# A change to a kernel

A Trainium2 kernel in Tile. Each change is traced through the code before it is run; then its result is given, and at the end why.

## The inputs

The reference program's inputs, by name, type and shape:

~~~text
x: float32 [4, 1024, 256]
ctx_1024: float32 [4, 77, 256]
L0_xattn_Wq: float32 [256, 1024]
L0_xattn_bq: float32 [1024]
L0_xattn_Wk: float32 [256, 1024]
L0_xattn_bk: float32 [1024]
L0_xattn_Wv: float32 [256, 1024]
L0_xattn_bv: float32 [1024]
L0_xattn_Wo: float32 [1024, 256]
L0_xattn_bo: float32 [256]
L0_xattn_gamma: float32 [256]
L0_xattn_beta: float32 [256]
L0_ffn_Wg: float32 [256, 32]
L0_ffn_W1: float32 [32, 256, 128]
L0_ffn_W2: float32 [32, 128, 256]
L0_ffn_W3: float32 [32, 256, 128]
L0_ffn_Ws1: float32 [256, 256]
L0_ffn_Ws2: float32 [256, 256]
L0_ffn_Ws3: float32 [256, 256]
~~~

## The kernel

This version passes the check below. Parts that the changes do not touch are left out, as marked.

~~~python
from contextlib import ExitStack, contextmanager
import concourse.bass as bass
import concourse.tile as tile
from concourse import mybir
from concourse.bass import ds
from concourse.masks import make_identity, make_upper_triangular
from concourse._compat import with_exitstack
F32 = mybir.dt.float32
I32 = mybir.dt.int32
U32 = mybir.dt.uint32
AF = mybir.ActivationFunctionType
ALU = mybir.AluOpType
AX = mybir.AxisListType
P = 128
NE = 32
NOSYNC = mybir.DependencyInfo(mybir.DependencyClass.NoSync, mybir.DependencyReason.DATA)
SYNC = mybir.DependencyInfo(mybir.DependencyClass.Sync, mybir.DependencyReason.DATA)
TOPK = 4
LINES = 33
PLACES = LINES * P
AUX = 16
@with_exitstack
# ... lines 23 to 45 left out
):
    nc = tc.nc
    T, D = x.shape
    B, SK, _ = cx.shape
    HD = Wq.shape[1]
    NH, DH = 16, 64
    NM = HD // P
    KC = D // P
    TB = 512
    NB = T // TB
    NC = TB // P
    HS = Ws1.shape[1]
    H = W1.shape[2]
    CAP = 4 * T * TOPK // NE
    NJ = T * TOPK // P + NE
    NA, BA = 64, 6
    NM_ = T * TOPK // P
    RG = 8
    assert BA * TB * TOPK - NE * (P - 1) > (NA - 1) * P
    ROW = D + AUX
    IDX, CODE, WGT, OFF = D, D + TOPK, D + 2 * TOPK, D + 3 * TOPK
    NK = NC * TOPK
    KEYS = NH * SK
    KT = (KEYS + P - 1) // P
    GROUPS = ((0, 6), (6, 11), (11, 16))
    const = ctx.enter_context(tc.tile_pool(name="const", bufs=1))
    dram = ctx.enter_context(tc.tile_pool(name="dram", bufs=1, space=bass.MemoryType.DRAM))
    ps = ctx.enter_context(tc.tile_pool(name="ps", bufs=8, space=bass.MemoryType.PSUM))
    xr = dram.tile([NE * PLACES + P, ROW], F32, tag="xr", name="xr")
    ys = dram.tile([T * TOPK + NJ * P, D], F32, tag="ys", name="ys")
    def bank(name):
        return ps.tile([P, 512], F32, tag="bank", name=name)
    ident = const.tile([P, P], F32, name="ident")
    make_identity(nc, ident)
    tri = const.tile([P, P], F32, name="tri")
    make_upper_triangular(nc, tri, diag=False)
    ones = const.tile([P, P], F32, name="ones")
    nc.gpsimd.memset(ones, 1.0)
    tri_in = const.tile([NE, NE], F32, name="tri_in")
    make_upper_triangular(nc, tri_in, diag=True)
    neg_half = const.tile([P, NC], F32, name="neg_half")
    nc.gpsimd.memset(neg_half, -0.5)
    iota_e = const.tile([P, NE], F32, name="iota_e")
    nc.gpsimd.iota(iota_e, [[1, NE]], base=0, channel_multiplier=0, allow_small_or_imprecise_dtypes=True)
    iota_j = const.tile([P, NJ], F32, name="iota_j")
    nc.gpsimd.iota(iota_j, [[1, NJ]], base=0, channel_multiplier=0, allow_small_or_imprecise_dtypes=True)
    iota_c = const.tile([P, T * TOPK // P], F32, name="iota_c")
# ... lines 93 to 99 left out
    iota_p = const.tile([P, 1], F32, name="iota_p")
    nc.gpsimd.iota(iota_p, [[0, 1]], base=0, channel_multiplier=1, allow_small_or_imprecise_dtypes=True)
    first_e = const.tile([NE, 1], F32, name="first_e")
# ... lines 103 to 109 left out
    y0 = [const.tile([P, NC, D], F32, name=f"y0_{b}") for b in range(NB)]
# ... lines 111 to 114 left out
    behind = const.tile([P, NJ], F32, name="behind")
# ... lines 116 to 122 left out
    xnd = dram.tile([NB, P, KC, TB], F32, tag="xnd", name="xnd")
    scatters, early, sents = [], [], []
    late_stack, att_stack, bw_stack = ExitStack(), ExitStack(), ExitStack()
    shx = ctx.enter_context(tc.tile_pool(name="shx", bufs=1))
    rt = ctx.enter_context(tc.tile_pool(name="rt", bufs=3, side="right"))
    sm = ctx.enter_context(tc.tile_pool(name="sm", bufs=4, side="right"))
    late = late_stack.enter_context(tc.tile_pool(name="late", bufs=1, side="right"))
    bw = bw_stack.enter_context(tc.tile_pool(name="bw", bufs=1, reuse_waits="tile"))
    gamma_b = late.tile([P, D], F32, name="gamma_b")
    beta_b = late.tile([P, D], F32, name="beta_b")
    wg = late.tile([P, KC, NE], F32, name="wg")
    EW = KC * 2 * H + D
    SEQ = KC * KEYS + KT * D
    we = bw.tile([P, NE * EW], F32, name="we")
# ... lines 137 to 140 left out
    def load_experts(e0, e1, part):
        if part < 4:
            k, i = part // 2, part % 2
            src = (W1, W3)[i][e0:e1, k * P : (k + 1) * P, :].rearrange("e p h -> p e h")
            nc.sync.dma_start(experts[:, e0:e1, (2 * k + i) * H : (2 * k + i + 1) * H], src)
        else:
            nc.sync.dma_start(experts[:, e0:e1, KC * 2 * H :], W2[e0:e1].rearrange("e h d -> h e d"))
    parts, e0 = {}, 0
    for b in range(B):
# ... lines 150 to 155 left out
    def load(blk):
        nc.sync.dma_start(y0[blk], x[blk * TB : (blk + 1) * TB, :].rearrange("(c p) d -> p c d", p=P))
        return y0[blk]
    def halves(b, k):
        f = KC * HD // 2 // k
        return [y0[b + i].rearrange("p c d -> p (c d)").rearrange("p (k f) -> p k f", f=f) for i in range(2)]
    with tc.tile_pool(name="prep", bufs=1) as prep:
        c_sb = prep.tile([P, NM, D], F32, tag="cw", name="c_sb")[:SK, :B, :]
        nc.sync.dma_start(c_sb, cx.rearrange("b s d -> s b d"))
        wv = halves(1, 1)
        for k in range(KC):
            nc.scalar.dma_start(wv[k][:, 0, :], Wv[k * P : (k + 1) * P, :])
        bv_s = prep.tile([P, NM], F32, name="bv_s")
        nc.sync.dma_start(bv_s, bv.rearrange("o (m p) -> p (o m)", p=P))
        bk_s = prep.tile([P, NM], F32, name="bk_s")
        nc.scalar.dma_start(bk_s, bk)
        bq_s = prep.tile([P, NM], F32, name="bq_s")
        nc.scalar.dma_start(bq_s, bq)
        bo_s = prep.tile([P, KC], F32, name="bo_s")
        nc.sync.dma_start(bo_s, bo.rearrange("(k p) -> p k", p=P))
        wo = halves(3, NM // 2)
        for i in range(2):
            nc.sync.dma_start(wo[i], Wo[i * HD // 2 : (i + 1) * HD // 2, :].rearrange("(m p) f -> p m f", p=P))
        wk = halves(5, 1)
        for k in range(KC):
            nc.scalar.dma_start(wk[k][:, 0, :], Wk[k * P : (k + 1) * P, :])
        xt_0 = load(0)
        wq = prep.tile([P, KC, HD], F32, name="wq")
        nc.sync.dma_start(wq, Wq.rearrange("(k p) f -> p k f", p=P))
        nc.scalar.dma_start(beta_b, beta.partition_broadcast(P))
        nc.scalar.dma_start(gamma_b, gamma.partition_broadcast(P))
        nc.scalar.dma_start(wg, Wg.rearrange("(k p) e -> p k e", p=P))
        cT = prep.tile([P, KC, B * SK], F32, name="cT")
# ... lines 189 to 195 left out
        def headed(w, bias, name):
            dst = prep.tile([P, NM, B * SK], F32, tag="kv", name=name)
# ... lines 198 to 214 left out
        vT = headed(wv, bv_s, "vT")
        def products(left, right, name):
            for m in range(NM):
                for k in range(KC):
                    for j in range(2):
# ... lines 220 to 222 left out
                        nc.tensor.matmul(
                            pm[:, : B * SK],
                            left[m // 4][r, m % 4, k * P : (k + 1) * P],
                            right[r, m, :],
                            start=True,
# ... lines 228 to 252 left out
        wqT = prep.tile([P, NM, D], F32, tag="cw", name="wqT")
# ... lines 254 to 275 left out
    wkp = att_stack.enter_context(tc.tile_pool(name="wkp", bufs=2))
    lt2 = late_stack.enter_context(tc.tile_pool(name="late2", bufs=1, side="right"))
    runs = {}
    @contextmanager
    def as_written():
        block = nc.cur_bb.bb
        if block is not runs.get(None):
            runs.clear()
            runs[None] = block
        n0 = len(block.instructions)
        yield
        assert nc.cur_bb.bb is block
        kinds = {i.name: "row" for i in scatters} | {i.name: "result" for i in sents}
        for i in block.instructions[n0:]:
            kind = kinds.get(i.name)
            before, run, of = runs.get(i.engine, ([], [], None))
            if kind is None or kind != of:
                before, run = run, []
            for name in before:
                tc.add_manual_dep(i, name, NOSYNC, reason="as written")
            runs[i.engine] = before, run + [i.name], kind
    def rstd_of(mv, eps, name):
        ve = sm.tile([P, NC], F32, tag="ve", name=f"ve_{name}")
        nc.gpsimd.tensor_scalar_add(ve, mv[:, :, 1], eps)
        rs = sm.tile([P, NC], F32, tag="rs", name=f"rs_{name}")
        nc.gpsimd.tensor_tensor(rs, ve, neg_half, ALU.pow)
        return rs
    def stats(mv, c, src, name):
        st = sm.tile([P, nc.vector.BN_STATS_DIM], F32, tag="st", name=f"st_{name}")
        nc.vector.bn_stats(st, src)
        nc.vector.bn_aggr(mv[:, c, :], st)
    def shift(mv, rs, name):
        sh = sm.tile([P, NC], F32, tag="sh", name=f"sh_{name}")
        nc.vector.scalar_tensor_tensor(sh, mv[:, :, 0], -1.0, rs, ALU.mult, ALU.mult)
        return sh
    def normal(dst, src, rs, sh, c):
        nc.scalar.activation(dst, src, AF.Identity, bias=sh[:, c : c + 1], scale=rs[:, c : c + 1])
    def means(name):
        return sm.tile([P, NC, 2], F32, tag="mv", name=f"mv_{name}", bufs=6)
    xts, qbs, qTs, mvs, probs, sums, pTs, xns, xnTs, lgs, ohs, tops, rows, hTs, pfs = ({} for _ in range(15))
    xts[0] = xt_0
    cums = {0: late.tile([P, NC, NE], F32, tag="cum", name="cum_0", bufs=2)}
    nc.gpsimd.memset(cums[0][:, 0, :], 0.0)
    NT = NB * NC
    sxs, sgs = {}, {}
    ws13 = shx.tile([P, KC, 2, HS], F32, name="ws13")
    ws2 = shx.tile([P, HS // P, D], F32, name="ws2")
    def measure_in(blk):
        mvs[blk, 1] = means(f"1_{blk}")
        for c in range(NC):
            stats(mvs[blk, 1], c, xts[blk][:, c, :], f"1_{blk}_{c}")
    def scale_in(blk):
        mv = mvs.pop((blk, 1))
        mvs[blk, 1] = mv, rstd_of(mv, 1e-5, f"1_{blk}")
    def norm_in(blk):
        xt = xts[blk]
        mv, rs = mvs.pop((blk, 1))
        sh = shift(mv, rs, f"1_{blk}")
        qb = late.tile([P, NC, D], F32, tag="qb", name=f"qb_{blk}", bufs=3)
        for c in range(NC):
            normal(qb[:, c, :], xt[:, c, :], rs, sh, c)
        qbs[blk] = qb
        mvs[blk] = means(f"2_{blk}")
    def keep(blk, c0, c1):
        for c in range(c0, c1):
            nc.vector.tensor_tensor(y0[blk][:, c, :], xts[blk][:, c, :], beta_b, ALU.add)
    def turn_in(blk):
        qb = qbs[blk]
        qT = wkp.tile([P, KC, TB], F32, tag="qT", name=f"qT_{blk}")
        for k in range(KC):
            pt = bank(f"pqT_{blk}_{k}")
            for c in range(NC):
                nc.tensor.transpose(pt[:, c * P : (c + 1) * P], qb[:, c, k * P : (k + 1) * P], ident)
            nc.scalar.copy(qT[:, k, :], pt)
        qTs[blk] = qT
    def bias_in(blk):
        nc.gpsimd.memset(qTs[blk][0:1, 0, :], 1.0)
    def scores(t, g):
        b, blk, o = t * P // (T // B), t // NC, t % NC * P
        h0, h1 = GROUPS[g]
        if g == 0:
            p = wkp.tile([P, NH, SK], F32, tag="p", name=f"p_{t}")
            su = sm.tile([P, NH], F32, tag="su", name=f"su_{t}", bufs=2)
            mx = sm.tile([P, NH], F32, tag="mx", name=f"mx_{t}", bufs=2)
# ... lines 360 to 373 left out
    def soften(t, g, sv):
        h0, h1 = GROUPS[g]
        su, mx = sums[t]
        for h in range(h0, h1):
            nc.scalar.activation(
                probs[t][:, h, :],
                sv[:, h - h0, :],
                AF.Exp,
                bias=mx[:, h : h + 1],
                accum_out=su[:, h : h + 1],
            )
    def invert(t):
        su, _ = sums[t]
        nc.vector.reciprocal(su, su)
    def divide(t):
        p, (su, _) = probs[t], sums.pop(t)
        for h0, h1 in GROUPS:
            nc.gpsimd.tensor_tensor(
                p[:, h0:h1, :],
                p[:, h0:h1, :],
                su[:, h0:h1].unsqueeze(2).to_broadcast([P, h1 - h0, SK]),
                ALU.mult,
            )
    def turn_p(t, i):
        p = probs[t].rearrange("p h s -> p (h s)")
        if i == 0:
            pTs[t] = wkp.tile([P, KT, P], F32, tag="pT", name=f"pT_{t}")
# ... lines 401 to 417 left out
    def output(t):
        b = t * P // (T // B)
        pT = pTs.pop(t)
        po = bank(f"po_{t}")
        for i in range(KT):
            n = min(P, KEYS - i * P)
            nc.tensor.matmul(
                po[:, :D], pT[:n, i, :], vo[b][:n, i, :], start=(i == 0), stop=(i == KT - 1)
            )
        return po
    def residual(t, po):
        blk, c = t // NC, t % NC
        qb = qbs[blk]
        nc.vector.tensor_tensor(qb[:, c, :], po[:, :D], qb[:, c, :], ALU.add)
        stats(mvs[blk], c, qb[:, c, :], f"2_{t}")
    def measure_out(blk, c0, c1):
        mv = mvs[blk]
        ve = sm.tile([P, NC], F32, tag="ve", name=f"ve_2_{blk}_{c0}")
        nc.gpsimd.tensor_scalar_add(ve[:, c0:c1], mv[:, c0:c1, 1], 1e-3)
        if c0 == 0:
            mvs[blk, 2] = sm.tile([P, NC], F32, tag="rs2", name=f"rs_2_{blk}", bufs=2)
        nc.gpsimd.tensor_tensor(mvs[blk, 2][:, c0:c1], ve[:, c0:c1], neg_half[:, c0:c1], ALU.pow)
    def settle(blk, c):
        y, qb = y0[blk], qbs[blk]
        mv, rs = mvs[blk], mvs[blk, 2]
        if c == 0:
            mvs[blk, 3] = means(f"3_{blk}")
        nc.vector.scalar_tensor_tensor(
            qb[:, c, :], qb[:, c, :], mv[:, c, 0:1], gamma_b, ALU.subtract, ALU.mult
        )
        nc.vector.scalar_tensor_tensor(
            y[:, c, :], qb[:, c, :], rs[:, c : c + 1], y[:, c, :], ALU.mult, ALU.add
        )
        stats(mvs[blk, 3], c, y[:, c, :], f"3_{blk}_{c}")
        if c == NC - 1:
            qbs.pop(blk), mvs.pop(blk), mvs.pop((blk, 2))
    def measure_ffn(blk):
        mv = mvs.pop((blk, 3))
        mvs[blk, 3] = mv, rstd_of(mv, 1e-5, f"3_{blk}")
    def norm_ffn(blk):
        y = y0[blk]
        mv3, rs3 = mvs.pop((blk, 3))
        sh = shift(mv3, rs3, f"3_{blk}")
        xn = rt.tile([P, NC, ROW], F32, tag="xn", name=f"xn_{blk}")
        for c in range(NC):
            normal(xn[:, c, :D], y[:, c, :], rs3, sh, c)
        xns[blk] = xn
    def turn_ffn(blk):
        xn = xns[blk]
        xnT = lt2.tile([P, KC, TB], F32, tag="xnT", name=f"xnT_{blk}", bufs=2)
# ... lines 468 to 472 left out
        if blk < NB - 2:
            nc.sync.dma_start(xnd[blk], xnT)
        else:
            sxs[blk] = xnT
        xnTs[blk] = xnT
    def gate(blk):
# ... lines 479 to 491 left out
    def turn_gate(blk):
        pr = sm.tile([P, NC, NE], F32, tag="pr", name=f"pr_{blk}", bufs=2)
        flat = pr.rearrange("p c e -> p (c e)")
        nc.scalar.copy(flat, lgs.pop(blk)[:, :P])
        lt = bank(f"lt_{blk}")
        nc.tensor.transpose(lt[:, :P], flat, ident)
        lgs[blk] = lt, pr
    def chances(blk):
        lt, pr = lgs.pop(blk)
        lv = lt[:, : NC * NE].rearrange("p (c e) -> p c e", e=NE)
        mx = sm.tile([P, NC], F32, tag="rmx", name=f"rmx_{blk}", bufs=2)
        nc.vector.tensor_reduce(mx, lv, AX.X, ALU.max)
        nc.vector.tensor_tensor(pr, lv, mx.unsqueeze(2).to_broadcast([P, NC, NE]), ALU.subtract)
        lgs[blk] = pr
    def powers(blk):
        nc.scalar.activation(lgs[blk], lgs[blk], AF.Exp)
    def choose(blk):
        pr = lgs.pop(blk)
        su = sm.tile([P, NC], F32, tag="rsu", name=f"rsu_{blk}", bufs=2)
        top = sm.tile([P, NC, 8], F32, tag="top", name=f"top_{blk}", bufs=2)
        ti = sm.tile([P, NC, 8], U32, tag="ti", name=f"ti_{blk}", bufs=2)
        for c in range(NC):
            nc.vector.max(top[:, c, :], pr[:, c, :])
            nc.vector.max_index(ti[:, c, :], top[:, c, :], pr[:, c, :])
        nc.vector.tensor_reduce(su, pr, AX.X, ALU.add)
        nc.vector.reciprocal(su, su)
        wt = sm.tile([P, NC, TOPK], F32, tag="wt", name=f"wt_{blk}", bufs=2)
        nc.vector.tensor_tensor(
            wt, top[:, :, :TOPK], su.unsqueeze(2).to_broadcast([P, NC, TOPK]), ALU.mult
        )
        idx = sm.tile([P, NK], F32, tag="idx", name=f"idx_{blk}", bufs=2)
        nc.vector.tensor_copy(idx.rearrange("p (c k) -> p c k", k=TOPK), ti[:, :, :TOPK])
        tops[blk] = wt, idx
    def mark(blk):
        _, idx = tops[blk]
        oh = lt2.tile([P, NK, NE], F32, tag="oh", name=f"oh_{blk}")
        nc.vector.tensor_tensor(
            oh,
            iota_e.unsqueeze(1).to_broadcast([P, NK, NE]),
            idx.unsqueeze(2).to_broadcast([P, NK, NE]),
            ALU.is_equal,
        )
        mask = sm.tile([P, NC, NE], F32, tag="mask", name=f"mask_{blk}", bufs=2)
        nc.vector.tensor_reduce(mask, oh.rearrange("p (c k) e -> p c e k", k=TOPK), AX.X, ALU.add)
        cums[blk + 1] = late.tile([P, NC, NE], F32, tag="cum", name=f"cum_{blk + 1}", bufs=2)
        for c in range(NC):
            to = cums[blk][:, c + 1, :] if c < NC - 1 else cums[blk + 1][:, 0, :]
            nc.vector.tensor_tensor(to, cums[blk][:, c, :], mask[:, c, :], ALU.add)
        ohs[blk] = oh, mask
    def count(blk):
        _, mask = ohs[blk]
        pf = bank(f"pf_{blk}")
        for w, m in ((tri, mask), (ones, cums.pop(blk))):
            nc.tensor.matmul(
                pf[:, : NC * NE], w, m.rearrange("p c e -> p (c e)"), start=(w is tri), stop=(w is ones)
            )
        pfs[blk] = pf
    def place(blk):
        oh, _ = ohs.pop(blk)
        (wt, idx), xn = tops.pop(blk), xns[blk]
        pos = sm.tile([P, NK], F32, tag="pos", name=f"pos_{blk}", bufs=2)
        pf = pfs.pop(blk)
        fours = [a.rearrange("p (c k) -> p c k", k=TOPK) for a in (idx, iota_c[:, blk * NK : (blk + 1) * NK], pos)]
        nc.gpsimd.tensor_copy(xn[:, :, IDX : IDX + TOPK], fours[0])
        nc.gpsimd.tensor_copy(xn[:, :, CODE : CODE + TOPK], fours[1])
        nc.gpsimd.memset(xn[:, :, OFF:], 0.0)
        oh4 = oh.rearrange("p (c k) e -> p c k e", k=TOPK)
        nc.vector.tensor_tensor(
            oh4,
            oh4,
            pf[:, : NC * NE].rearrange("p (c e) -> p c e", e=NE).unsqueeze(2).to_broadcast([P, NC, TOPK, NE]),
            ALU.mult,
        )
        nc.vector.tensor_reduce(pos, oh, AX.X, ALU.add)
        row = sm.tile([P, NK], I32, tag="row", name=f"row_{blk}", bufs=2)
        nc.vector.scalar_tensor_tensor(row, idx, float(PLACES), pos, ALU.mult, ALU.add)
        nc.vector.scalar_tensor_tensor(
            xn[:, :, WGT : WGT + TOPK], fours[2], float(CAP), wt, ALU.is_lt, ALU.mult
        )
        rows[blk] = row
    def send(blk, i0, i1):
        row, xn = rows[blk], xns[blk]
        for i in range(i0, i1):
            c = i // TOPK
            sct = nc.gpsimd.indirect_dma_start(
                out=xr,
                out_offset=bass.IndirectOffsetOnAxis(ap=row[:, i : i + 1], axis=0),
                in_=xn[:, c, :],
                in_offset=None,
            )
            tc.declare_no_dep(sct.ins, group="rows", reason="distinct rows")
            tc.add_to_no_dep_group("rows", sct.ins)
            scatters.append(sct.ins)
            if blk < BA:
                early.append(sct.ins)
            else:
                tc.declare_no_dep(sct.ins, group="firsts", reason="distinct rows")
                tc.add_to_no_dep_group("lates", sct.ins)
    def fetch_shared(blk, engine):
        sxs[blk] = sxp.tile([P, KC, TB], F32, tag="sx", name=f"sx_{blk}")
        engine.dma_start(sxs[blk], xnd[blk])
    def shared_in(blk, f, act):
        if f == 0:
            hTs[blk] = hs.tile([P, HS // P, TB], F32, tag="hT", name=f"hT_{blk}")
        xnT = sxs[blk]
        ph = [bank(f"ph{i}_{blk}_{f}") for i in range(2)]
        for i in range(2):
            for k in range(KC):
                nc.tensor.matmul(
                    ph[i],
                    ws13[:, k, i, f * P : (f + 1) * P],
                    xnT[:, k, :],
                    start=(k == 0),
                    stop=(k == KC - 1),
                )
        sg = hs.tile([P, TB], F32, tag="sg", name=f"sg_{blk}_{f}", bufs=2)
        nc.scalar.activation(sg, ph[0], act, scale=0.5 if act == AF.Tanh else 1.0)
        sgs[blk, f] = sg, ph, act
    def shared_mid(blk, f):
        sg, ph, act = sgs.pop((blk, f))
        if act == AF.Silu:
            nc.vector.tensor_tensor(hTs[blk][:, f, :], ph[1], sg, ALU.mult)
        else:
            nc.vector.scalar_tensor_tensor(sg, sg, 1.0, ph[0], ALU.add, ALU.mult)
            nc.vector.scalar_tensor_tensor(hTs[blk][:, f, :], sg, 0.5, ph[1], ALU.mult, ALU.mult)
    def shared_out(blk):
        hT = hTs[blk]
        for c2 in range(NC // 2):
            pz = bank(f"pz_{blk}_{c2}")
            for c in range(2):
                for f in range(HS // P):
                    nc.tensor.matmul(
                        pz[:, c * D : (c + 1) * D],
                        hT[:, f, (2 * c2 + c) * P : (2 * c2 + c + 1) * P],
                        ws2[:, f, :],
                        start=(f == 0),
                        stop=(f == HS // P - 1),
                    )
            sgs[blk, 2 + c2] = pz
    def shared_add(blk, then=None):
        for c2 in range(NC // 2):
            pz = sgs.pop((blk, 2 + c2))
            yv = y0[blk][:, 2 * c2 : 2 * c2 + 2, :].rearrange("p c d -> p (c d)")
            nc.vector.tensor_tensor(yv, pz, yv, ALU.add)
            if then:
                then(2 * blk + c2)
    measure_in(0)
    scale_in(0)
    norm_in(0)
    turn_in(0)
    bias_in(0)
    keep(0, 0, NC)
    xts[1] = load(1)
    with as_written():
        for t in range(NT):
            blk, c = t // NC, t % NC
            ffn, old = blk - 1, blk - 2
            ahead = blk + 1 < NB
            if c == 0 and blk + 2 < NB:
                xts[blk + 2] = load(blk + 2)
            if t == 0:
                nc.sync.dma_start(xr[NE * PLACES :, :], none)
                nc.sync.dma_start(
                    xr[: NE * PLACES, :].rearrange("(e q) r -> q e r", q=PLACES)[:P],
                    none.unsqueeze(1).to_broadcast([P, NE, ROW]),
                )
            if t == 18:
                nc.sync.dma_start(ws13[:, :, 0, :], Ws1.rearrange("(k p) f -> p k f", p=P))
                nc.sync.dma_start(ws13[:, :, 1, :], Ws3.rearrange("(k p) f -> p k f", p=P))
                nc.sync.dma_start(ws2, Ws2.rearrange("(k p) f -> p k f", p=P))
            if t in parts:
                load_experts(*parts[t])
            if c == 1 and ahead:
                scale_in(blk + 1)
            if c == 1 and ffn >= 0:
                measure_out(ffn, 2, 4)
            if c == 3 and ahead:
                bias_in(blk + 1)
            if c == 3:
                measure_out(blk, 0, 2)
            if c == 3 and ffn >= 0:
                measure_ffn(ffn)
            if c == 1 and old >= 0:
                gate(old)
            if c == 3 and old >= 0:
                count(old)
            sv = [scores(t, g) for g in range(2)]
            if c == 1 and old >= 0:
                turn_gate(old)
                chances(old)
            soften(t, 0, sv[0])
            if c == 1 and old >= 0:
                powers(old)
            soften(t, 1, sv[1])
            sv.append(scores(t, 2))
            if t >= 1:
                for i in range(3):
                    turn_p(t - 1, i)
            soften(t, 2, sv[2])
            if c == 0 and old >= 0:
                turn_ffn(old)
            if c == 2 and ahead:
                turn_in(blk + 1)
            if c == 0 and ahead:
                measure_in(blk + 1)
            if c == 1 and old >= 0:
                choose(old)
            if c == 2 and old >= 0:
                mark(old)
            if c == 3 and old >= 0:
                place(old)
            invert(t)
            divide(t)
            if c == 1 and ahead:
                norm_in(blk + 1)
            if c == 3 and ffn >= 0:
                norm_ffn(ffn)
            if c == 3:
                settle(blk, 0)
            elif ffn >= 0:
                settle(ffn, c + 1)
            if c >= 2 and ahead:
                keep(blk + 1, 2 * c - 4, 2 * c - 2)
            if t >= 11:
                b11, c11 = divmod(t - 11, NC)
                send(b11, c11 * TOPK, (c11 + 1) * TOPK)
            if t >= 1:
                residual(t - 1, output(t - 1))
        z, y = NB - 1, NB - 2
        assert BA == y
        msum_a = sm.tile([P, NE], F32, tag="msum_a", name="msum_a", bufs=1)
        nc.vector.tensor_copy(msum_a, cums[BA][:, 0, :])
        left = [(y - 1, i) for i in range(NK)]
        def sends(n):
            for blk, i in left[:n]:
                send(blk, i, i + 1)
            del left[:n]
        del left[:4]
        measure_out(z, 2, 3)
        settle(z, 1)
        sends(3)
        turn_ffn(y)
        for i in range(3):
            turn_p(NT - 1, i)
        settle(z, 2)
        residual(NT - 1, output(NT - 1))
        measure_out(z, 3, 4)
        gate(y)
        turn_gate(y)
        chances(y)
        powers(y)
        settle(z, 3)
        sends(2)
        measure_ffn(z)
    att_stack.close()
    hs_stack = ExitStack()
    hs = hs_stack.enter_context(tc.tile_pool(name="hs", bufs=1))
    tb = hs_stack.enter_context(tc.tile_pool(name="tb", bufs=1))
    tabs = {}
    e_col = tb.tile([NE, P], F32, name="e_col")
    k_a = tb.tile([NE, 1], F32, name="k_a")
    def tables(which, pairs, n):
        def small(name, dt=F32):
            return tb.tile([NE, 1], dt, tag=f"{name}_{which}", name=f"{name}_{which}")
        def wide(name, p=NE, dt=F32):
            return tb.tile([p, n], dt, tag=f"{name}_{which}" if p != NE else name, name=f"{name}_{which}")
        first = which == "a"
        p_cnt = bank(f"p_cnt_{which}")
        nc.tensor.matmul(p_cnt[:NE, 0:1], pairs, ones[:, 0:1], start=True, stop=True)
        cnt = small("cnt")
        nc.vector.tensor_copy(cnt, p_cnt[:NE, 0:1])
        n_up = small("n_up", I32)
        nc.vector.tensor_scalar_add(n_up, cnt, 0.0 if first else float(P - 1))
        n_sh = small("n_sh", I32)
        nc.vector.tensor_single_scalar(n_sh, n_up, 7, op=ALU.logical_shift_right)
        nt = small("nt")
        nc.vector.tensor_copy(nt, n_sh)
        if first:
            nc.vector.tensor_scalar(e_col, ones[:NE, :], iota_p[:NE, :], None, ALU.mult)
        else:
            nc.vector.tensor_tensor(nt, nt, k_a, ALU.subtract)
            most = small("most")
            nc.vector.tensor_scalar(most, cnt, -float(P), 0.0, ALU.add, ALU.max)
        yield
        p_end = bank(f"p_end_{which}")
        nc.tensor.matmul(p_end[:NE, 0:1], tri_in, nt, start=True, stop=True)
        end, start = small("end"), small("start")
        nc.vector.tensor_copy(end, p_end[:NE, 0:1])
        nc.vector.tensor_tensor(start, end, nt, ALU.subtract)
        if first:
            nc.vector.tensor_scalar(start, start, float(NA), None, ALU.min)
            nc.vector.tensor_scalar(end, end, float(NA), None, ALU.min)
            nc.vector.tensor_tensor(k_a, end, start, ALU.subtract)
            base = start
        else:
            base = small("base")
            nc.vector.tensor_tensor(base, start, k_a, ALU.subtract)
        yield
        oj, t1, t2 = wide("oj"), wide("t1"), wide("t2")
        nc.vector.tensor_scalar(oj, iota_j[:NE, :n], start, None, ALU.is_ge)
        nc.vector.tensor_scalar(t1, iota_j[:NE, :n], end, None, ALU.is_ge)
        nc.vector.tensor_tensor(oj, oj, t1, ALU.subtract)
        nc.vector.tensor_scalar(t2, iota_j[:NE, :n], base, float(P), ALU.subtract, ALU.mult)
        if not first:
            nc.vector.tensor_copy(t1, t2)
            nc.vector.tensor_scalar(t2, t2, most, None, ALU.min)
            nc.vector.tensor_tensor(t1, t1, t2, ALU.subtract)
            nc.vector.tensor_tensor(t1, t1, oj, ALU.mult)
        nc.vector.scalar_tensor_tensor(t2, t2, first_e, oj, ALU.add, ALU.mult)
        yield
        p_r = bank(f"p_r_{which}")
        nc.tensor.matmul(p_r[0:1, :n], ones[:NE, 0:1], t2, start=True, stop=True)
        p_e = bank(f"p_e_{which}")
        nc.tensor.matmul(p_e[:, :n], e_col, oj, start=True, stop=True)
        r_tab, e_tab = wide("r_tab", 1, I32), wide("e_tab", 1, I32)
        nc.vector.tensor_scalar_add(r_tab, p_r[0:1, :n], float(NE * PLACES))
        e_all, again = wide("e_all", P), None
        nc.vector.tensor_copy(e_all, p_e[:, :n])
        nc.vector.tensor_copy(e_tab, e_all[0:1, :])
        if not first:
            p_lo = bank(f"p_lo_{which}")
            nc.tensor.matmul(p_lo[:, :n], ones[:NE, :], t1, start=True, stop=True)
            again = wide("again", P)
            nc.vector.tensor_scalar(again, p_lo[:, :n], iota_p, None, ALU.is_gt)
        tabs[which] = r_tab, e_tab, e_all, again
        if not first:
            p_n = bank("p_n")
            nc.tensor.matmul(p_n[0:1, 0:1], nt, ones[:NE, 0:1], start=True, stop=True)
            n_i = tb.tile([1, 1], I32, name="n_i")
            nc.vector.tensor_scalar(n_i, p_n[0:1, 0:1], float(RG - 1 + NA - NM_), 0.0, ALU.add, ALU.max)
            n_more = tb.tile([1, 1], I32, name="n_more")
            nc.vector.tensor_single_scalar(n_more, n_i, 3, op=ALU.logical_shift_right)
            tabs["more"] = n_more
        yield
    with as_written():
        for part in range(5):
            load_experts(*parts[NT + 1 + part])
        ta = tables("a", msum_a, NA)
        choose(y)
        shared_in(y, 0, AF.Tanh)
        norm_ffn(z)
        mark(y)
        sends(7)
        shared_mid(y, 0)
        next(ta)
        shared_in(y, 1, AF.Tanh)
        turn_ffn(z)
        count(y)
        gate(z)
        next(ta)
        place(y)
        assert not left
        left += [(y, i) for i in range(NK)]
        turn_gate(z)
        chances(z)
        powers(z)
        next(ta)
        shared_mid(y, 1)
        shared_out(y)
        next(ta)
        choose(z)
        shared_in(z, 0, AF.Silu)
        mark(z)
        count(z)
        msum_z = sm.tile([P, NE], F32, tag="msum_z", name="msum_z", bufs=1)
        nc.vector.tensor_copy(msum_z, cums[NB][:, 0, :])
        tz = tables("z", msum_z, NJ - NA)
        sends(5)
        shared_mid(z, 0)
        place(z)
        left += [(z, i) for i in range(NK)]
        shared_in(z, 1, AF.Silu)
        shared_add(y)
        shared_mid(z, 1)
        sends(11)
        shared_out(z)
        shared_add(z)
    late_stack.close()
    sxp = ctx.enter_context(tc.tile_pool(name="sxp", bufs=3, side="right"))
    def registers(table, j0, engine, most):
        _, vals = nc.values_load_multi_w_load_instructions(
            table[0:1, j0 : j0 + RG],
            engines=[engine],
            min_val=0,
            max_val=most,
            skip_runtime_bounds_check_because="whole numbers by their making",
        )
        return vals
    bp_stack = ExitStack()
    bp = bp_stack.enter_context(tc.tile_pool(name="bp", bufs=2, reuse_waits="tile"))
    ev, groups = [], {}
    def table(j):
        return (*tabs["a"], j) if j < NA else (*tabs["z"], j - NA)
    def fetch(j):
        g = bp.tile([P, RG, ROW], F32, tag="g", name=f"g_{j}")
        r_tab, e_tab, _, _, jt = table(j)
        for i, r in enumerate(registers(r_tab, jt, mybir.EngineType.SP, NE * PLACES)):
            got = nc.sync.dma_start(g[:, i, :], xr[ds(r, P), :])
            for x in early if j < NA else scatters:
                tc.add_manual_dep(got.ins, x.name, SYNC, reason="reads what was scattered")
            if j < NA:
                tc.declare_no_dep(got.ins, group="lates", reason="distinct rows")
                tc.add_to_no_dep_group("firsts", got.ins)
        ev.extend(registers(e_tab, jt, mybir.EngineType.PE, NE - 1))
        groups[j // RG] = [g]
    def find(j, step):
        n = groups[j // RG]
        g = n[0]
        _, _, e_all, again, jt = table(j)
        if step == 0:
            eq = bp.tile([P, RG, TOPK], F32, tag="eq", name=f"eq_{j}")
            nc.vector.tensor_tensor(
                eq,
                g[:, :, IDX : IDX + TOPK],
                e_all[:, jt : jt + RG].unsqueeze(2).to_broadcast([P, RG, TOPK]),
                ALU.is_equal,
            )
            n += [eq, None]
            if again is not None:
                none_ = bp.tile([P, RG], F32, tag="none_", name=f"none_{j}")
                nc.vector.tensor_tensor(none_, g[:, :, OFF], again[:, jt : jt + RG], ALU.max)
                n[2] = none_
        elif step == 1:
            cw = bp.tile([P, RG, 2, TOPK], F32, tag="cw", name=f"cw_{j}")
            nc.vector.tensor_tensor(
                cw,
                g[:, :, CODE : CODE + 2 * TOPK].rearrange("p g (i k) -> p g i k", k=TOPK),
                n[1].unsqueeze(2).to_broadcast([P, RG, 2, TOPK]),
                ALU.mult,
            )
            own = bp.tile([P, RG, 2], F32, tag="own", name=f"own_{j}")
            nc.vector.tensor_reduce(own, cw, AX.X, ALU.add)
            n.append(own)
        else:
            place_ = bp.tile([P, RG], I32, tag="place", name=f"place_{j}")
            if n[2] is None:
                nc.vector.tensor_copy(place_, n[3][:, :, 0])
            else:
                far = bp.tile([P, RG], F32, tag="far", name=f"far_{j}")
                nc.vector.tensor_tensor(far, behind[:, j : j + RG], n[3][:, :, 0], ALU.subtract)
                nc.vector.tensor_tensor(far, far, n[2], ALU.mult)
                nc.vector.tensor_tensor(place_, n[3][:, :, 0], far, ALU.add)
            n.append(place_)
    def expert_in(j, _):
        g = groups[j // RG][0]
        pt = bank(f"pgT_{j}")
        for k in range(KC):
            nc.tensor.transpose(pt[:, k * P : (k + 1) * P], g[:, j % RG, k * P : (k + 1) * P], ident)
        gT = bp.tile([P, KC, P], F32, tag="gT", name=f"gT_{j}")
        nc.vector.tensor_copy(gT.rearrange("p k t -> p (k t)"), pt[:, :D])
        return gT
    def expert_mid(j, gT):
        ph = bank(f"peh_{j}")
        for k in range(KC):
            nc.tensor.matmul(
                ph[:, : 2 * H],
                gT[:, k, :],
                we[:, ds(ev[j] * EW + k * 2 * H, 2 * H)],
                start=(k == 0),
                stop=(k == KC - 1),
            )
        h = bp.tile([P, H], F32, tag="h", name=f"h_{j}")
        nc.scalar.activation(h, ph[:, :H], AF.Silu)
        nc.vector.tensor_tensor(h, ph[:, H : 2 * H], h, ALU.mult)
        return h
    def expert_turn(j, h):
        pt = bank(f"phT_{j}")
        nc.tensor.transpose(pt[:, :P], h, ident)
        hT = bp.tile([P, P], F32, tag="ehT", name=f"ehT_{j}")
        nc.scalar.copy(hT, pt[:, :P])
        return hT
    def expert_out(j, hT):
        py = bank(f"py_{j}")
        nc.tensor.matmul(py[:, :D], hT, we[:, ds(ev[j] * EW + KC * 2 * H, D)], start=True, stop=True)
        y = bp.tile([P, D], F32, tag="y", name=f"y_{j}", bufs=6)
        own, place_ = groups[j // RG][3:]
        i = j % RG
        nc.vector.tensor_scalar(y, py[:, :D], own[:, i, 1:2], None, ALU.mult)
        sent = nc.gpsimd.indirect_dma_start(
            out=ys,
            out_offset=bass.IndirectOffsetOnAxis(ap=place_[:, i : i + 1], axis=0),
            in_=y,
            in_offset=None,
        )
        tc.declare_no_dep(sent.ins, group="results", reason="distinct places")
        tc.add_to_no_dep_group("results", sent.ins)
        sents.append(sent.ins)
    steps = [expert_in, expert_mid, expert_turn, expert_out]
    made = {}
    with as_written():
        fetch(0)
        for j in range(NM_ + len(steps)):
            if j % RG == 1 and j + RG - 1 <= NM_:
                fetch(j + RG - 1)
            if j in (4 * RG + 4, 5 * RG + 4, 6 * RG + 4):
                fetch_shared(j // RG - 4, nc.sync)
            for i, step in enumerate(steps):
                jj = j - i
                if 0 <= jj < NM_:
                    made[jj, i + 1] = step(jj, made.pop((jj, i), None))
            if j % 3 == 0:
                sends(1)
            if j in (2, 5, 8, 11):
                next(tz)
            if j < NM_ and j % RG in (0, 1, 2):
                find(j // RG * RG, j % RG)
            if j == NM_ - 2 * RG:
                more = {
                    e: nc.values_load(
                        tabs["more"],
                        engines=[e],
                        min_val=0,
                        max_val=(NJ - NM_) // RG,
                        skip_runtime_bounds_check_because="at most as many tiles as are laid out",
                    )
                    for e in mybir.ALL_ENGINES
                }
                tc.switch_hint(more, (NJ - NM_) // RG + 1, label="more")
            if j == NM_:
                shared_in(0, 0, AF.Silu)
            if j == NM_ + 1:
                shared_mid(0, 0)
                shared_in(0, 1, AF.Silu)
            if j == NM_ + 2:
                shared_mid(0, 1)
                fetch_shared(3, nc.scalar)
    ahead = groups[NM_ // RG][0]
    for n in tc.Switch(more, (NJ - NM_) // RG + 1, hint="more"):
        end = NM_ + n * RG
        groups.clear(), made.clear()
        groups[NM_ // RG] = [ahead]
        del ev[NM_ + RG :]
        with as_written():
            for j in range(NM_, end + len(steps)):
                if j % RG == 1 and j + RG - 1 < end:
                    fetch(j + RG - 1)
                for i, step in enumerate(steps):
                    jj = j - i
                    if NM_ <= jj < end:
                        made[jj, i + 1] = step(jj, made.pop((jj, i), None))
                if j < end and j % RG in (0, 1, 2):
                    find(j // RG * RG, j % RG)
                if j == end:
                    shared_out(0)
                if j == end + 1:
                    shared_add(0)
    bp_stack.close()
    hs_stack.close()
    bw_stack.close()
    hs = ctx.enter_context(tc.tile_pool(name="hs2", bufs=2))
    tl = ctx.enter_context(tc.tile_pool(name="tl", bufs=8))
    HC = NC // 2
    ysk = ys[: T * TOPK, :].rearrange("(b c p k) d -> b p c k d", c=HC, p=P, k=TOPK)
    def gather(hb):
        blk, c0 = hb // 2, hb % 2 * HC
        g = tl.tile([P, HC, TOPK, D], F32, tag="gy", name=f"gy_{hb}")
        got = nc.sync.dma_start(g, ysk[hb])
        for x in sents:
            tc.add_manual_dep(got.ins, x.name, SYNC, reason="reads what was scattered")
        return hb, g
    def gathered(hb, g):
        blk, c0 = hb // 2, hb % 2 * HC
        y = y0[blk][:, c0 : c0 + HC, :]
        nc.vector.tensor_tensor(g[:, :, :2, :], g[:, :, :2, :], g[:, :, 2:, :], ALU.add)
        nc.vector.tensor_tensor(y, y, g[:, :, 0, :], ALU.add)
        nc.vector.tensor_tensor(y, y, g[:, :, 1, :], ALU.add)
    def store(hb):
        blk, c0 = hb // 2, hb % 2 * HC
        r0 = hb * HC * P
        nc.scalar.dma_start(
            out[r0 : r0 + HC * P, :].rearrange("(c p) d -> p c d", p=P), y0[blk][:, c0 : c0 + HC, :]
        )
    NS = NB - 2
    order = [*range(2 * NS, 2 * NB), *range(2 * NS)]
    adding = [[], [0, 1, 2, 3], [4, 5, 6], [7, 8, 9], [10, 11, 12], [13, 14, 15]]
    with as_written():
        come = [gather(hb) for hb in order[:8]]
        def add(i):
            gathered(*come[i])
            if i + 8 < 2 * NB:
                come.append(gather(order[i + 8]))
        shared_in(1, 0, AF.Silu)
        shared_in(1, 1, AF.Silu)
        shared_mid(1, 0)
        for blk in range(1, NS):
            todo = list(adding[blk])
            last = blk == NS - 1
            if blk + 3 < NS:
                fetch_shared(blk + 3, nc.scalar)
            for i in todo[:1]:
                add(i)
            shared_mid(blk, 1)
            for i in adding[blk - 1]:
                store(order[i])
            if last:
                store(order[todo[0]])
            if not last:
                shared_in(blk + 1, 0, AF.Silu)
            shared_out(blk)
            for i in todo[1:2]:
                add(i)
            if not last:
                shared_mid(blk + 1, 0)
                shared_in(blk + 1, 1, AF.Silu)
            for i in todo[2:]:
                add(i)
            shared_add(blk, store if last else None)
_OUT = ((4, 1024, 256), "float32")
def kernel(**inputs):
    import numpy as _np
    import concourse.bacc as _bacc
    import concourse.tile as _tile
    from concourse import mybir as _mybir
    from concourse.bass_utils import run_bass_kernel_spmd as _run
    given = {k: _np.asarray(a) for k, a in inputs.items()}
    att, ffn = "L0_xattn_", "L0_ffn_"
    def columns(a):
        return a.reshape(-1, P).T
    laid = {
        "x": given["x"].reshape(-1, given["x"].shape[-1]),
        "ctx": given["ctx_1024"],
        "Wq": given[att + "Wq"],
        "bq": columns(given[att + "bq"]),
        "Wk": given[att + "Wk"],
        "bk": columns(given[att + "bk"]),
        "Wv": given[att + "Wv"],
        "bv": given[att + "bv"].reshape(1, -1),
        "Wo": given[att + "Wo"],
        "bo": given[att + "bo"],
        "gamma": given[att + "gamma"],
        "beta": given[att + "beta"],
        "Wg": given[ffn + "Wg"],
        "W1": given[ffn + "W1"],
        "W2": given[ffn + "W2"],
        "W3": given[ffn + "W3"],
        "Ws1": given[ffn + "Ws1"],
        "Ws2": given[ffn + "Ws2"],
        "Ws3": given[ffn + "Ws3"],
    }
    nc = _bacc.Bacc("TRN2", target_bir_lowering=False, num_devices=1)
    arrays, args = {}, []
    for name, a in laid.items():
        a = _np.ascontiguousarray(a)
        arrays[f"in_{name}"] = a
        args.append(nc.dram_tensor(f"in_{name}", a.shape, _mybir.dt.from_np(a.dtype), kind="ExternalInput").ap())
    shape, dtype = _OUT
    o = nc.dram_tensor(
        "out_0", (shape[0] * shape[1], shape[2]), _mybir.dt.from_np(_np.dtype(dtype)), kind="ExternalOutput"
    )
    args.append(o.ap())
    with _tile.TileContext(nc) as tc:
        kernel_body(tc, *args)
    r = _run(nc, [arrays], core_ids=[0])
    return r.results[0]["out_0"].reshape(shape)
~~~

## The check

Each version is built for the chip and then run in the instruction-level simulator with its race detector on. The run must end, and the outputs must be finite and agree with the reference within bounds. A version can fail by a data race, a semaphore race, a deadlock, NaN or inf, wrong values, a read of memory that it has not written, or a refusal by the build. The simulator fills memory that was never written with NaN and refuses most reads of bytes that still belong to an earlier tile. Tile gives a tile its slot at its first write; tiles of one tag take their slots in the order in which the code first writes them, while other ready work may be reordered; a deadlock over slots is found when the kernel is built.

## Change 1, to the kernel above

~~~diff
--- before.py
+++ after.py
@@ -717,6 +717,9 @@
                 send(b11, c11 * TOPK, (c11 + 1) * TOPK)
             if t >= 1:
                 residual(t - 1, output(t - 1))
+        sxs[0] = late.tile([P, NC, D], F32, tag="qb", name="sx_0", bufs=3)
+        sxs[0] = sxs[0].rearrange("p c d -> p (c d)").rearrange("p (k t) -> p k t", k=KC)
+        nc.sync.dma_start(sxs[0], xnd[0])
         z, y = NB - 1, NB - 2
         assert BA == y
         msum_a = sm.tile([P, NE], F32, tag="msum_a", name="msum_a", bufs=1)
@@ -847,23 +850,30 @@
         powers(z)
         next(ta)
         shared_mid(y, 1)
+        shared_in(0, 0, AF.Silu)
+        choose(z)
         shared_out(y)
         next(ta)
-        choose(z)
-        shared_in(z, 0, AF.Silu)
         mark(z)
+        shared_mid(0, 0)
+        shared_in(0, 1, AF.Silu)
         count(z)
         msum_z = sm.tile([P, NE], F32, tag="msum_z", name="msum_z", bufs=1)
         nc.vector.tensor_copy(msum_z, cums[NB][:, 0, :])
         tz = tables("z", msum_z, NJ - NA)
-        sends(5)
-        shared_mid(z, 0)
+        sends(12)
         place(z)
         left += [(z, i) for i in range(NK)]
+        shared_mid(0, 1)
+        shared_in(z, 0, AF.Silu)
+        shared_add(y)
+        shared_out(0)
+        shared_mid(z, 0)
         shared_in(z, 1, AF.Silu)
-        shared_add(y)
+        shared_add(0)
         shared_mid(z, 1)
-        sends(11)
+        sends(20)
+        assert not left
         shared_out(z)
         shared_add(z)
     late_stack.close()
@@ -984,13 +994,11 @@
             if j % RG == 1 and j + RG - 1 <= NM_:
                 fetch(j + RG - 1)
             if j in (4 * RG + 4, 5 * RG + 4, 6 * RG + 4):
-                fetch_shared(j // RG - 4, nc.sync)
+                fetch_shared(j // RG - 3, nc.sync)
             for i, step in enumerate(steps):
                 jj = j - i
                 if 0 <= jj < NM_:
                     made[jj, i + 1] = step(jj, made.pop((jj, i), None))
-            if j % 3 == 0:
-                sends(1)
             if j in (2, 5, 8, 11):
                 next(tz)
             if j < NM_ and j % RG in (0, 1, 2):
@@ -1008,13 +1016,13 @@
                 }
                 tc.switch_hint(more, (NJ - NM_) // RG + 1, label="more")
             if j == NM_:
-                shared_in(0, 0, AF.Silu)
+                shared_in(1, 0, AF.Silu)
             if j == NM_ + 1:
-                shared_mid(0, 0)
-                shared_in(0, 1, AF.Silu)
+                shared_mid(1, 0)
+                shared_in(1, 1, AF.Silu)
             if j == NM_ + 2:
-                shared_mid(0, 1)
-                fetch_shared(3, nc.scalar)
+                shared_mid(1, 1)
+                fetch_shared(4, nc.scalar)
     ahead = groups[NM_ // RG][0]
     for n in tc.Switch(more, (NJ - NM_) // RG + 1, hint="more"):
         end = NM_ + n * RG
@@ -1032,9 +1040,9 @@
                 if j < end and j % RG in (0, 1, 2):
                     find(j // RG * RG, j % RG)
                 if j == end:
-                    shared_out(0)
+                    shared_out(1)
                 if j == end + 1:
-                    shared_add(0)
+                    shared_add(1)
     bp_stack.close()
     hs_stack.close()
     bw_stack.close()
@@ -1063,37 +1071,38 @@
         )
     NS = NB - 2
     order = [*range(2 * NS, 2 * NB), *range(2 * NS)]
-    adding = [[], [0, 1, 2, 3], [4, 5, 6], [7, 8, 9], [10, 11, 12], [13, 14, 15]]
+    adding = [[], [], [0, 1, 2, 3], [4, 5, 6, 7], [8, 9, 10, 11], [12, 13, 14, 15]]
     with as_written():
         come = [gather(hb) for hb in order[:8]]
         def add(i):
             gathered(*come[i])
             if i + 8 < 2 * NB:
                 come.append(gather(order[i + 8]))
-        shared_in(1, 0, AF.Silu)
-        shared_in(1, 1, AF.Silu)
-        shared_mid(1, 0)
-        for blk in range(1, NS):
+        shared_in(2, 0, AF.Silu)
+        shared_in(2, 1, AF.Silu)
+        shared_mid(2, 0)
+        for blk in range(2, NS):
             todo = list(adding[blk])
             last = blk == NS - 1
             if blk + 3 < NS:
                 fetch_shared(blk + 3, nc.scalar)
-            for i in todo[:1]:
+            for i in todo[: 1 + last]:
                 add(i)
             shared_mid(blk, 1)
             for i in adding[blk - 1]:
                 store(order[i])
             if last:
-                store(order[todo[0]])
+                for i in todo[:2]:
+                    store(order[i])
             if not last:
                 shared_in(blk + 1, 0, AF.Silu)
             shared_out(blk)
-            for i in todo[1:2]:
+            for i in todo[1 + last : 2 + last]:
                 add(i)
             if not last:
                 shared_mid(blk + 1, 0)
                 shared_in(blk + 1, 1, AF.Silu)
-            for i in todo[2:]:
+            for i in todo[2 + last :]:
                 add(i)
             shared_add(blk, store if last else None)
 _OUT = ((4, 1024, 256), "float32")
~~~

### Trace

1. Hunks in order.
 - After the t loop: a new tile `sx_0` in pool `late`, tag `qb`, bufs=3, viewed as [P, KC, TB], filled by a sync DMA from `xnd[0]`.
 - Third `as_written` block: block 0's `shared_in/mid/out/add` are threaded between y and z. `choose(z)` moves up. Sends become 12 and 20, with an assert. Tags touched: `hT`, `sg`, `bank`.
 - Expert loop: `fetch_shared` index +1, the `sends(1)` line removed, shared block 0 replaced by 1, `fetch_shared(4)` replaces 3.
 - Switch: `shared_out(1)`, `shared_add(1)`.
 - Tail: `adding` regrouped, loop starts at 2, slices use `1 + last`.

2. Constants: T=4096, D=256, so NB=8, NC=4, KC=2, NK=16, NM_=128, z=7, y=6, NS=6.

3. Shape of `sx_0`. [128, 4, 256] flattens to 1024 columns and splits with k=2 into 2 x 512, equal to `xnd[0]` and to the matmul's `xnT[:, k, :]` of 512 columns. Bytes per partition match the tag's other tiles (4 KiB), so the pool does not grow.

4. Which slot does `sx_0` get, and is it free? `qb_0` to `qb_7` are first written by `norm_in`, `qb_7` at t=25 (blk 6, c=1, ahead). `sx_0` is the ninth tile of three slots, so it needs an older tile's release. `qb_5` is last touched in `settle(5, 3)`, at t=26 (`settle(ffn, c + 1)` with c=2); `qb_6` ends likewise at t=30. Only `qb_7` is still live, used by `settle(z, 1..3)` and `residual`. The DMA therefore waits on instructions that all precede it in the code, and the sync queue is not held by a later one.

5. Who writes `xnd[0]`? `turn_ffn(0)` runs at t=8 (c=0, old=0) and has `if blk < NB - 2: nc.sync.dma_start(xnd[blk], xnT)`. The Trainium skill's DMA page says that one queue does not order a read after an earlier DMA's write; a completion wait is needed. `xnd` is a DRAM tile whose accesses Tile tracks, so the new read gets a semaphore wait on that write. Does something replace `sxs[0]` afterwards? `turn_ffn(y)` and `turn_ffn(z)` set only keys 6 and 7, and `fetch_shared` now starts at 1. The readers `shared_in(0, 0)` and `(0, 1)` both stand before `late_stack.close()`.

6. Tag `hT`, one slot in `hs`, taken at `shared_mid(blk, 0)`.
 - y: mid(y,0), mid(y,1), then `shared_out(y)` as the last reader.
 - 0: mid(0,0) comes after `shared_out(y)`; last reader `shared_out(0)`.
 - z: mid(z,0) follows `shared_out(0)`; last reader `shared_out(z)`.
 - 1: mid(1,0) at j=129 is later still.
 `shared_in(z, 0)` calls `hs.tile` before `shared_out(0)`, which could look like two live tiles. It writes only `sg` and banks, though; the slot is taken at mid(z,0), so no cycle arises.

7. Tag `sg`, two slots: in(0,0) writes after mid(y,1), in(0,1) after mid(0,0), in(z,0) after mid(0,1), in(z,1) after mid(z,0). At most one older tile is unread at any of these writes. Keys of `sgs` carry the block number, so three interleaved blocks do not collide.

8. Banks, eight in all, counted live in code order from mid(y,1), where the printed allocations are all consumed.
 - in(0,0): 2. out(y): 4. Fourth `next(ta)`: p_r and p_e make 6, then 4.
 - mid(0,0): 2. in(0,1): 4. count(z): 5. place(z): 4.
 - mid(0,1): 2. in(z,0): 4. add(y): 2. out(0): 4. mid(z,0): 2.
 - in(z,1): 4. add(0): 2. mid(z,1): 0. out(z): 2, then 0.
 The peak is 6. `as_written` keeps each engine's instructions in code order (except inside runs of scatters, which use no bank), so the written sequence is a feasible one and the PE never waits for a bank freed behind itself.

9. PSUM contents: `pz` holds two column groups, each finishing f=0,1 before the next starts. The skill's PSUM page says `first_mm` clears bits and not data, so the first finished group survives. Tile orders the DVE reads in `shared_add` against the writes.

10. `choose(z)` needs `lgs[z]` after `powers(z)`, which precedes it. `mark(z)` still follows it, then `count(z)` and `place(z)`. The `wt`/`idx` tags have two buffers, and y's were consumed in `place(y)`.

11. Sends. After the loop 12 entries remain of block 5; 3, 2 and 7 empty them, as `assert not left` requires. `left` then gains 16 of y. `sends(12)` leaves 4; `place(z)` supplies `rows[7]` before 16 more are added, making 20; `sends(20)` empties the list and the new assert holds. No send of z comes before its row indices exist.

12. Removing `sends(1)`: does any wait go with it? `fetch(64)` at j=57 lists `scatters`; the old sends ended at j=45, and now all are in the list earlier. For j < 64 the fetch waits on `early` and skips `lates` by `declare_no_dep`. Its full tiles are counted from `msum_a`, blocks below BA, so later positions lie in other rows, whichever side of the fetch the scatter stands.

13. The removed rows also broke up runs of `sents` on GpSimd. Now all results form one run without mutual order. Could slots of `y` (bufs=6) deadlock? `y_{j+6}` needs only one of the older `y` tiles sent; each of those sends needs only its own `y` and `place_`, both produced earlier. Sent j+1 moving ahead of sent j creates no wait on something after it. Destinations are distinct, and `gather` adds a Sync dep on every one of `sents`.

14. Tag `sx`, three slots: j=36, 44, 52 give 4-3, 5-3, 6-3, blocks 1, 2, 3. `fetch_shared(4)` at j=130 takes `sx_1`'s slot, last read by in(1,1) at j=129. In the tail, blk=2 fetches 5 into `sx_2`'s slot, last read by `shared_in(2, 1)` above it. Blocks 2 to 5 all have a source before their first read.

15. Switch: every branch runs `shared_out(1)` at j=end and `shared_add(1)` at end+1. `shared_out` sets `sgs[1, 2..3]` anew in each branch, so the pops succeed. For n=0, j=128..131 covers both; `hT_1` was completed at j=130.

16. Tail. `order` is 12..15, then 0..11.
 - blk 2 adds i=0; 1; 2,3. blk 3 adds 4..7 and stores hb 12..15 (y, z, already shared-added).
 - blk 4 adds 8..11 and stores hb 0..3 (blocks 0 and 1, added in the third section and in the Switch).
 - blk 5: adds 12,13, stores hb 4..7 (blocks 2, 3 done), then hb 8, 9 (block 4 done). `todo[2:3]` is 14, `todo[3:]` is 15; `shared_add(5, store)` then stores 10 and 11.
 All 16 halves are gathered once and stored once, after both additions. `come[8]` exists from `add(0)`, and each `gy` slot is released by the add just before its reuse.

17. Tail banks and `hs2` (two `hT`): in(2,0), in(2,1) hold 4 banks; each trip peaks at 4. hT_4 at mid(4,0) follows out(2). Nothing exceeds a slot count.

18. The bodies of `gate`, `settle` and `turn_ffn` are partly left out, but their order with the new lines is visible. The riskiest new access is the DMA into the `qb` slot: it is closed by `settle(5, 3)` at t=26 on the release side and by the tracked write in `turn_ffn(0)` on the data side. The forecast is that the version passes.

Verdict before the run: it passes the check (chance of passing: 92 in 100).

### Result

The version passed the check. It also gave the right result on a Trainium2 chip.

## Why change 1 passed

A near version produced NaN or inf:

~~~text
output 0 (4, 1024, 256): relative error nan (under 2e-2 is asked for); farthest at (2, 256, 0): nan for -1.0813653469085693; 65536 of 1048576 elements are not finite
~~~

From that version to this one:

~~~diff
--- before.py
+++ after.py
@@ -1087,5 +1087,5 @@
             if blk + 3 < NS:
                 fetch_shared(blk + 3, nc.scalar)
-            for i in todo[:1]:
+            for i in todo[: 1 + last]:
                 add(i)
             shared_mid(blk, 1)
@@ -1093,14 +1093,15 @@
                 store(order[i])
             if last:
-                store(order[todo[0]])
+                for i in todo[:2]:
+                    store(order[i])
             if not last:
                 shared_in(blk + 1, 0, AF.Silu)
             shared_out(blk)
-            for i in todo[1:2]:
+            for i in todo[1 + last : 2 + last]:
                 add(i)
             if not last:
                 shared_mid(blk + 1, 0)
                 shared_in(blk + 1, 1, AF.Silu)
-            for i in todo[2:]:
+            for i in todo[2 + last :]:
                 add(i)
             shared_add(blk, store if last else None)
~~~

The change moves one half from the end of the `adding` list for block 4 to block 5: `adding[5]` is now `[12, 13, 14, 15]`. The rule comes from the code: each of the 16 halves needs one `store`, since nothing else writes the output.

In the last trip, `for i in adding[blk - 1]` stores `order[8..11]`, halves 4 to 7. `shared_add(blk, store if last else None)` stores halves 10 and 11. Halves 8 and 9, `order[12]` and `order[13]`, are left to `for i in todo[:2]: store(order[i])`, and `todo[: 1 + last]` makes both adds stand before those stores.

The near version kept `store(order[todo[0]])`, which stores half 8 only. Half 9 was added in SBUF but never written out. Its rows are 9 * 256 = 2304 to 2559, which is row 256 of batch 2, and 256 rows of 256 are 65536 elements. The message gives exactly `(2, 256, 0)` and 65536 non-finite elements, the simulator's NaN fill.

In the earlier kernel `adding[5]` was `[13, 14, 15]`, so `todo[0]` was half 9, and half 8 went out with `adding[4]`.

The trace in hindsight. The forecast was right. Step 16 decided it: it listed the halves stored in the last trip, with "then hb 8, 9 (block 4 done)", and counted 16 stores; the near version stores 15. Its adds, gathers and slices recount correctly, as do the banks of step 8 and the sends of step 11.

Step 13 is false in "all results form one run": the Switch branches issue results in another block, where `runs.clear()` starts anew, and the loads for `mybir.ALL_ENGINES` at j = 112 likely split the main loop's run too. Its conclusion on `y` slots stands. Step 1 calls the second `as_written` block the third, and step 18 names `settle` among the partly left-out bodies although it is printed in full; neither slip bears on the verdict.

Step 18 ranked the DMA into the `qb` slot as riskiest; the near version broke at the store coverage instead. The pass settles the slot and bank doubts for this version, and the ordering doubts on the paths that ran. The store coverage rests on printed lines alone; the starting count of step 8 also needs the body of `gate`, which is partly left out.

To carry over. When a change regroups a list of work that a loop's last trip handles by fixed positions, list every output piece and check that each is added and then stored once, the last trip's special cases included.
